# A change to a kernel

A Trainium2 kernel in Tile for eight cores. Each change is traced through the code before it is run; then its result is given, and at the end why.

## The inputs

The reference program's inputs, by name, type and shape, before any split over the cores:

~~~text
x: bfloat16 [8, 128, 64, 64]
L0_conv_off_w: bfloat16 [27, 128, 3, 3]
L0_conv_off_b: bfloat16 [27]
L0_conv_w: bfloat16 [128, 128, 3, 3]
L0_conv_b: bfloat16 [128]
L0_conv_gamma: bfloat16 [128]
L0_conv_beta: bfloat16 [128]
L1_conv_gate_w: bfloat16 [4, 128]
L1_conv_gate_b: bfloat16 [4]
L1_conv_gate_bias: bfloat16 [4]
L1_conv_expert_w: bfloat16 [4, 128, 128, 3, 3]
L1_conv_expert_b: bfloat16 [4, 128]
L1_conv_shared_w: bfloat16 [128, 128, 3, 3]
L1_conv_shared_b: bfloat16 [128]
~~~

## The kernel

This version passes the check below.

~~~python
from itertools import chain
import ml_dtypes
import numpy as np
import concourse.bass as bass
from concourse import mybir
from concourse.kernels.custom_comms.operand import get_peer_info
from concourse.libnrt import ArmIdentity
BF = mybir.dt.bfloat16
F32 = mybir.dt.float32
ALU = mybir.AluOpType
ACTF = mybir.ActivationFunctionType
AX = mybir.AxisListType
H = W = 64
C = 128
NT = 11
PW = 72
PH = 70
KJ = 216
GROUPS = [list(range(8))]
def input_shard_spec():
    return {"x": (("core_a", "core_b", "hbm"), None, None, None)}
ARM_PA = {a.logical: a.pa for a in (ArmIdentity(k, n=128) for k in range(128))}
def to_root(logical):
    return get_peer_info(ARM_PA[logical], ARM_PA[logical - logical % 8])
def fview(t, off, dims):
    return bass.AP(t.tensor, t.offset + off, [t.ap[0], *dims])
class Balance:
    def __init__(self, nc):
        self.nc, self.v, self.a = nc, 0.0, 0.0
    def on(self, which, out, in_, n):
        if which:
            self.a += n * 0.834 + 60
            self.nc.scalar.activation(out=out, in_=in_, func=ACTF.Copy)
        else:
            self.v += n * 1.042 + 70
            self.nc.vector.tensor_copy(out=out, in_=in_)
    def copy(self, out, in_, n, bias=None, rate=1.042):
        nc = self.nc
        cv, ca = n * rate + 70, n * 0.834 + (150 if bias is not None else 60)
        if self.v + cv <= self.a + ca:
            self.v += cv
            if bias is None:
                nc.vector.tensor_copy(out=out, in_=in_)
            else:
                nc.vector.tensor_scalar(out=out, in0=in_, scalar1=bias, scalar2=None, op0=ALU.add)
        else:
            self.a += ca
            if bias is None:
                nc.scalar.activation(out=out, in_=in_, func=ACTF.Copy)
            else:
                nc.scalar.activation(out=out, in_=in_, func=ACTF.Identity, bias=bias)
def kernel(tc, ins, outs):
    nc = tc.nc
    x_in = ins["x"]
    out = outs[0]
    ve, sc, gp, pe, sy = nc.vector, nc.scalar, nc.gpsimd, nc.tensor, nc.sync
    bal = Balance(nc)
    OFF = 67
    ident_np = np.eye(128, dtype=np.float32)
    grp_np = np.kron(np.eye(32, dtype=np.float32), np.full((4, 4), 0.25, np.float32))
    big_np = np.zeros((128, OFF + 128), np.float32)
    shf_np = np.zeros((128, 128), np.float32)
    prm_np = np.zeros((128, 128), np.float32)
    ind_np = np.zeros((128, 2), np.float32)
    for g in range(4):
        for dy in range(5):
            for dx in range(5):
                big_np[32 * g + dy * 5 + dx, OFF + 12 * dy + dx] = 1.0
        for k in range(9):
            shf_np[32 * g + 18 + k, 32 * g + k] = 1.0
            prm_np[2 * k, 32 * g + k] = 1.0
            prm_np[2 * k + 1, 32 * g + 9 + k] = 1.0
            prm_np[18 + k, 32 * g + 18 + k] = 1.0
            ind_np[32 * g + 9 + k, 0] = 1.0
        ind_np[32 * g:32 * g + 18, 1] = 1.0
    tri_np = np.zeros((128, 4, 4), np.float32)
    for i in range(4):
        tri_np[:, i, :i] = -1e-38
    dd_np = np.tile(2.0 - np.arange(5, dtype=np.float32), (128, 1))
    eps_np = np.zeros((128, 2), np.float32)
    eps_np[:, 1] = 1e-5 / 0.75
    f32_np = np.concatenate([grp_np * 0.75, ind_np, tri_np.reshape(128, 16), dd_np, eps_np], axis=1)
    avg_np = np.concatenate([grp_np, ident_np], axis=1) / 4096.0
    bf_np = np.concatenate([ident_np, big_np, shf_np, prm_np, avg_np], axis=1).astype(ml_dtypes.bfloat16)
    gen_np = np.full((128, 13 + 531), -1e6, np.float32)
    for a in range(10):
        for b in range(12):
            gen_np[12 * a + b, 0:7] = [3.0 - a - 10 * i for i in range(7)]
            gen_np[12 * a + b, 7:13] = [3.0 - b - 12 * j for j in range(6)]
    gen_np[:, 13:277] = np.tile(np.repeat(np.arange(4), 6), NT)
    gen_np[:, 277:541] = (6 * np.arange(NT)[:, None, None] + np.arange(6) + np.zeros((4, 1))).reshape(-1)
    gen_np[:, 541:544] = [-1, 0, 1]
    gen_d = nc.inline_tensor(np.ascontiguousarray(gen_np), name="consts_gen")
    f32_d = nc.inline_tensor(np.ascontiguousarray(f32_np), name="consts_f32")
    bf_d = nc.inline_tensor(np.ascontiguousarray(bf_np), name="consts_bf")
    with (
        tc.sbuf_pool(name="cst", bufs=1) as cst,
        tc.sbuf_pool(name="wk", bufs=1) as wk,
        tc.tile_pool(name="dr", bufs=1, space=bass.MemoryType.DRAM) as dr,
    ):
        s1_cm = tc.sbuf_pool(name="s1", bufs=1)
        s1 = s1_cm.__enter__()
        xb = cst.tile([128, H * W], BF, name="xb")
        xsrc = x_in.rearrange("b c h w -> (b c) (h w)")
        for i in range(4):
            sy.dma_start(out=xb[:, i * 1024:(i + 1) * 1024], in_=xsrc[:, i * 1024:(i + 1) * 1024])
        cf = cst.tile([128, f32_np.shape[1]], F32, name="cf")
        sy.dma_start(out=cf[:], in_=f32_d[:, :])
        cb = cst.tile([128, bf_np.shape[1]], BF, name="cb")
        sy.dma_start(out=cb[:], in_=bf_d[:, :])
        offw_raw = s1.tile([27, C * 9], BF, name="offw_raw")
        sy.dma_start(out=offw_raw[:], in_=ins["L0_conv_off_w"].rearrange("o c h w -> o (c h w)"))
        xr = [s1.tile([128, 18, 68], BF, name="xr%d" % i) for i in range(4)]
        w0_raw = s1.tile([128, C * 9], BF, name="w0_raw")
        for i in range(4):
            r0, r1 = max(16 * i - 1, 0), min(16 * i + 17, 64)
            f0 = r0 - 16 * i + 1
            sy.dma_start(out=xr[i][:, f0:f0 + r1 - r0, 1:65], in_=xsrc[:, r0 * 64:r1 * 64].rearrange("p (h w) -> p h w", w=64))
            if i == 1:
                sy.dma_start(out=w0_raw[:], in_=ins["L0_conv_w"].rearrange("o c h w -> o (c h w)"))
        offb = s1.tile([27, 1], BF, name="offb")
        rows = s1.tile([12, 128], BF, name="rows")
        with nc.allow_non_contiguous_dma(reason="small vectors"):
            gp.dma_start(out=offb[:], in_=ins["L0_conv_off_b"].rearrange("(p o) -> p o", o=1))
        for j, k in enumerate(["L0_conv_b", "L0_conv_gamma", "L0_conv_beta", "L1_conv_shared_b"]):
            sy.dma_start(out=rows[j:j + 1, :], in_=ins[k].rearrange("(o p) -> o p", o=1))
        sy.dma_start(out=rows[4:8, :], in_=ins["L1_conv_expert_b"][:, :])
        sy.dma_start(out=rows[8:12, :], in_=ins["L1_conv_gate_w"][:, :])
        ident = cb[:, 0:128]
        big = cb[:, 128:256 + OFF]
        shf = cb[:, 256 + OFF:384 + OFF]
        prm = cb[0:27, 384 + OFF:512 + OFF]
        avg = cb[:, 512 + OFF:768 + OFF]
        grp = cf[:, 0:128]
        ind = cf[:, 128:129]
        offrow = cf[:, 129:130]
        tri = cf[:, 130:146].rearrange("p (i j) -> p i j", i=4)
        dd = cf[:, 146:151]
        epsr = cf[:, 151:153]
        late_w = cst.tile([128, 5, C * 9], BF, name="ew_raw")
        gb = cst.tile([128, 8], BF, name="gb")
        nhalf = cst.tile([128, 1], F32, name="nhalf")
        ve.memset(nhalf[:], -0.5)
        onesr = cst.tile([1, 128], BF, name="onesr")
        ve.memset(onesr[:], 1.0)
        allst = cst.tile([128, 9, 4], F32, name="allst")
        ve.memset(allst[:, 8, 0:3], 0.0)
        ve.memset(allst[:, 8, 3:4], 8e-5)
        gam8 = cst.tile([128, 1], F32, name="gam8")
        gbf = cst.tile([128, 8], F32, name="gbf")
        xs = s1.tile([128, NT, PH, 12], BF, name="xs")
        ve.memset(xs[:, :, 0:3, :], 0.0)
        ve.memset(xs[:, :, 67:70, :], 0.0)
        ve.memset(xs[:, 0, 3:67, 0:3], 0.0)
        ve.memset(xs[:, 10, 3:67, 7:12], 0.0)
        hbcs = []
        for i in range(2):
            hb = s1.tile([128, 2, 9, 264], BF, name="hbc%d" % i)
            gp.memset(hb[:].rearrange("p a k f -> p (a k f)").bitcast(mybir.dt.uint32), 0)
            hbcs.append(hb)
        warm = wk.tile([128, 1], F32, name="warm")
        sc.activation(out=warm[:], in_=nhalf[:], func=ACTF.Sigmoid)
        offw = s1.tile([128, 9, 32], BF, name="offw")
        offw_r = s1.tile([128, 9, 32], BF, name="offw_r")
        wsum_o = s1.tile([128, 32], F32, name="wsum_o")
        w0 = s1.tile([128, 9, 128], BF, name="w0")
        strips = s1.tile([120, 7, NT, 128], BF, name="strips")
        y66 = cst.tile([128, H, 66], BF, name="y66")
        sm = cst.tile([128, 12], F32, name="sm")
        ob = cst.tile([128, 6], F32, name="obias")
        epsc = cst.tile([128, 4], F32, name="epsc")
        ve.memset(epsc[:], 0.0)
        ve.memset(epsc[:, 3:4], 1e-5 / 128)
        psb_cm = tc.psum_pool(name="psb", bufs=4)
        psb = psb_cm.__enter__()
        if True:
            stats = wk.tile([128, 6, 6], F32, name="stats")
            sst = wk.tile([128, 2, 2], F32, name="sst")
            agm = wk.tile([128, 10], F32, name="agm")
            junk = s1.tile([128, 512], BF, name="junk")
            nmr = wk.tile([128, 1], F32, name="nmr")
            m, nm, r, mx = agm[:, 3:4], agm[:, 5:6], agm[:, 7:8], agm[:, 8:9]
            X, XS = xb[:], xs[:]
            pt = psb.tile([128, 2, 512], F32, name="pt", tag="b2")
            gps = psb.tile([128, 2, 512], F32, name="gps", tag="b2")
            def warm_pe(n):
                for _ in range(n):
                    pe.matmul(pt[:, 1, :], lhsT=xb[:, 0:128], rhs=xb[:, 0:512], start=True, stop=True)
            def warm_main(n):
                pw = psm["m"].tile([128, 512], F32, name="pwm", tag="f")
                for _ in range(n):
                    pe.matmul(pw[:], lhsT=ident, rhs=xb[:, 0:512], start=True, stop=True)
            def borders(eng, Q):
                x0 = xr[Q][:, 0, :]
                if Q in (0, 3):
                    eng.tensor_copy(out=xr[Q][:, 17 * (Q == 3), :], in_=m.to_broadcast([128, 68]))
                eng.tensor_copy(out=fview(x0, 0, [[68, 18]]), in_=m.to_broadcast([128, 18]))
                eng.tensor_copy(out=fview(x0, 65, [[68, 18], [1, 3]]), in_=fview(m, 0, [[0, 18], [0, 3]]))
            def statistics():
                for i, ch in enumerate((0, 1, 2, 3, 4, 6)):
                    ve.bn_stats(out=stats[:, i, :], in_=xb[:, ch * 512:(ch + 1) * 512])
                for i, ch in enumerate((5, 7)):
                    src = xb[:, ch * 512:(ch + 1) * 512]
                    sc.activation(out=junk[:], in_=src, func=ACTF.Copy, scale=1.0 / 3072, accum_out=sst[:, i, 0:1])
                    sc.activation(out=junk[:], in_=src, func=ACTF.Square, scale=3072.0 ** -0.5, accum_out=sst[:, i, 1:2])
                for k in range(9):
                    pe.matmul(pt[:, 0, 32 * k:32 * k + 32], lhsT=fview(offw_raw[:], k, [[9, 128]]), rhs=prm[:, 0:32], start=True, stop=True)
                sc.activation(out=offw[:], in_=pt[:, 0, 0:288].rearrange("p (k m) -> p k m", m=32), func=ACTF.Copy)
                ve.bn_aggr(out=agm[:, 0:2], in_=stats[:])
                ve.scalar_tensor_tensor(out=mx, in0=sst[:, 0, 0:1], scalar=sst[:, 1, 0:1], in1=agm[:, 0:1], op0=ALU.add, op1=ALU.add)
                ve.scalar_tensor_tensor(out=agm[:, 2:3], in0=sst[:, 0, 1:2], scalar=sst[:, 1, 1:2], in1=agm[:, 1:2], op0=ALU.add, op1=ALU.add)
                ve.scalar_tensor_tensor(out=agm[:, 9:10], in0=agm[:, 0:1], scalar=agm[:, 0:1], in1=agm[:, 2:3], op0=ALU.mult, op1=ALU.add)
                ps = gps[:, 0, 0:2]
                pe.matmul(ps, lhsT=grp, rhs=epsr, start=True, stop=False, skip_group_check=True)
                pe.matmul(ps, lhsT=grp, rhs=agm[:, 8:10], start=False, stop=True, skip_group_check=True)
                pe.matmul(gps[:, 1, 0:1], lhsT=prm, rhs=offb[:], start=True, stop=False, skip_group_check=True)
                warm_pe(4)
                ve.tensor_copy(out=agm[:, 3:5], in_=ps)
                ve.tensor_scalar(out=nm, in0=m, scalar1=-1.0, scalar2=None, op0=ALU.mult)
                ve.scalar_tensor_tensor(out=agm[:, 6:7], in0=m, scalar=nm, in1=agm[:, 4:5], op0=ALU.mult, op1=ALU.add)
                gp.tensor_tensor(out=r, in0=agm[:, 6:7], in1=nhalf[:], op=ALU.pow)
                borders(ve, 0)
                ve.tensor_scalar(out=offw_r[:], in0=offw[:], scalar1=r, scalar2=None, op0=ALU.mult)
                ve.tensor_tensor(out=nmr[:], in0=nm, in1=r, op=ALU.mult)
                ve.tensor_reduce(out=wsum_o[:], in_=offw_r[:].rearrange("p k m -> p m k"), axis=AX.X, op=ALU.add)
            def offset_bias():
                for g in range(4):
                    pe.matmul(gps[32 * g:32 * g + 32, 1, 0:1], lhsT=wsum_o[:], rhs=nm, start=False, stop=True, tile_position=(0, 32 * g), skip_group_check=True)
                ve.tensor_copy(out=ob[:, 5:6], in_=gps[:, 1, 0:1])
                ve.tensor_scalar(out=ob[:, 0:5], in0=dd, scalar1=ob[:, 5:6], scalar2=None, op0=ALU.add)
            def small_vectors():
                pt = psb.tile([128, 16], F32, name="prw", tag="b2")
                pe.matmul(pt[:, 0:12], lhsT=rows[:], rhs=ident[0:12, 0:12], start=True, stop=True)
                sc.activation(out=sm[:], in_=pt[:, 0:12], func=ACTF.Copy)
                gp.tensor_scalar(out=gam8[:], in0=sm[:, 1:2], scalar1=8.0 ** 0.5, scalar2=None, op0=ALU.mult)
            def gn_apply(r0, r1):
                nr = r1 - r0
                def rng(eng, t0, t1, c0, c1):
                    n = t1 - t0
                    src = fview(X, r0 * 64 + 6 * t0 - 3 + c0, [[6, n], [64, nr], [1, c1 - c0]])
                    dst = fview(XS, t0 * PH * 12 + (r0 + 3) * 12 + c0, [[PH * 12, n], [12, nr], [1, c1 - c0]])
                    if eng is sc:
                        sc.activation(out=dst, in_=src, func=ACTF.Identity, scale=r, bias=nmr[:])
                    else:
                        eng.tensor_scalar(out=dst, in0=src, scalar1=m, scalar2=r, op0=ALU.subtract, op1=ALU.mult)
                rng(ve, 0, 1, 3, 12)
                rng(sc, 7, 10, 0, 12)
                rng(ve, 1, 7, 0, 12)
                rng(ve, 10, 11, 0, 7)
            def conv_weights():
                for k3 in range(2):
                    pt = psb.tile([128, 1, 1024], BF, name="ptw", tag="b2")
                    for kk in range(5 - k3):
                        pe.transpose(pt[:, 0, kk * 128:kk * 128 + 128], fview(w0_raw[:], 5 * k3 + kk, [[9, 128]]), ident)
                    sc.activation(out=w0[:, 5 * k3:5 + 4 * k3, :], in_=pt[:, 0, 0:(5 - k3) * 128].rearrange("p (k o) -> p k o", o=128), func=ACTF.Copy)
            flag = wk.tile([128, 4], F32, name="flag")
            ld = {}
            frow = wk.tile([1, 128], F32, name="frow")
            over = wk.tile([1, 1], mybir.dt.int32, name="over")
            ccs = {}
            oct_ = {}
            def offconv(Q):
                pa = psm["m"].tile([128, 512], F32, name="pa", tag="b", bufs=7)[:, 0:264] if psm else psb.tile([128, 264], F32, name="pa", tag="b2")[:]
                for k in range(9):
                    ky, kx = divmod(k, 3)
                    for g in range(4):
                        rhs = fview(xr[Q][:, 0, :], (4 * g + ky) * 68 + kx, [[68, 4], [1, 6], [6, NT]])
                        pe.matmul(pa[32 * g:32 * g + 32, :], lhsT=offw_r[:, k, :], rhs=rhs,
                                  start=(k == 0), stop=(k == 8), tile_position=(0, 32 * g))
                    if (Q, k) == (0, 4):
                        offset_bias()
                oct_[Q] = pa
            hts = {}
            hds = {}
            def hats_act(Q):
                pa = oct_[Q]
                sg = s1.tile([128, 264], BF, name="sg", bufs=2)
                sc.activation(out=sg[:], in_=pa, func=ACTF.Sigmoid, bias=ob[:, 5:6])
                ab = s1.tile([128, 5, 264], BF, name="ab", bufs=2)
                for d in range(5):
                    sc.activation(out=ab[:, d, :], in_=pa, func=ACTF.Abs, bias=ob[:, d:d + 1])
                hts[Q] = sg, ab
                bal.a += 2200
            def hats_pe(Q):
                sg, ab = hts[Q]
                pm = psm["m"].tile([128, 512], F32, name="pm", tag="b", bufs=7)[:, 0:264] if psm else psb.tile([128, 264], F32, name="pm", tag="b2")[:]
                pe.matmul(pm, lhsT=shf, rhs=sg[:], start=True, stop=True)
                hts[Q] = pm, ab
            def hats_mask(Q):
                pm, ab = hts[Q]
                mk = s1.tile([128, 264], BF, name="mk", bufs=2)
                ve.tensor_scalar(out=mk[:], in0=pm, scalar1=ind, scalar2=None, op0=ALU.add)
                hts[Q] = mk, ab
                bal.v += 400
            def hats_dve(Q, eng=None):
                eng = eng or ve
                mk, ab = hts[Q]
                hb = s1.tile([128, 5, 264], BF, name="hb", bufs=2)
                hm = s1.tile([128, 5, 264], BF, name="hm", bufs=2)
                for d0, d1 in (((0, 2), (2, 4), (4, 5)) if Q == 0 else ((0, 5),)):
                    eng.tensor_scalar(out=hb[:, d0:d1, :], in0=ab[:, d0:d1, :], scalar1=1.0, scalar2=1.0, op0=ALU.min, op1=ALU.subtract)
                    eng.tensor_tensor(out=hm[:, d0:d1, :], in0=hb[:, d0:d1, :], in1=mk[:].unsqueeze(1).to_broadcast([128, d1 - d0, 264]), op=ALU.mult)
                hd = dr.tile([5, 128, 264], BF, name="hd%d" % Q)
                if Q == 0:
                    for g in range(4):
                        (gp if g % 2 == 0 else sy).dma_start(out=hd[:, 32 * g:32 * g + 18, :].rearrange("d r f -> r d f"), in_=hm[32 * g:32 * g + 18, :, :])
                else:
                    sy.dma_start(out=hd[:, 0:114, :].rearrange("d r f -> r d f"), in_=hm[0:114, :, :])
                hds[Q] = hd
            def hats_read(Q):
                hd = hds[Q]
                hbc = hbcs[Q % 2]
                for g in range(4):
                    for ax in range(2):
                        r0 = 32 * g + 9 * ax
                        src = hd[:, r0:r0 + 9, :].rearrange("d k f -> d (k f)")
                        src = (src.unsqueeze(1) if ax == 0 else src.unsqueeze(0)).to_broadcast([5, 5, 2376])
                        (gp if Q == 0 and ax == 1 else sy).dma_start(out=hbc[32 * g:32 * g + 25, ax, :, :].rearrange("p k f -> p (k f)"), in_=src)
            def hats_flag(Q):
                ve.tensor_reduce(out=flag[:, Q:Q + 1], in_=hts[Q][1][:, 2, :], axis=AX.X, op=ALU.max)
                bal.v += 400
            def cmul(Q, eng, p0=0, p1=128):
                hbc = hbcs[Q % 2]
                if p0 == 0:
                    ccs[Q] = s1.tile([128, 9, 264], BF, name="cc", bufs=2)
                for k in range(0, 9, 3):
                    eng.tensor_tensor(out=ccs[Q][p0:p1, k:k + 3, :], in0=hbc[p0:p1, 0, k:k + 3, :], in1=hbc[p0:p1, 1, k:k + 3, :], op=ALU.mult)
            def late_transposes(i, part):
                t0, t1 = ((0, 6), (6, NT))[part]
                pt = psm["m"].tile([120, 1024], BF, name="ptl", tag="b", bufs=7)
                for t in range(t0, t1):
                    pe.transpose(pt[:, (t - t0) * 128:(t - t0) * 128 + 128], xs[:, t, 10 * i:10 * i + 10, :].rearrange("p a b -> p (a b)"), ident)
                n = (t1 - t0) * 128
                bal.copy(strips[:, i, t0:t1, :], pt[:, 0:n].rearrange("p (t c) -> p t c", c=128), n, rate=0.53)
            tps = {}
            psm = {}
            def transposes(i, part=None):
                if part != 1:
                    tps[i] = pt = psb.tile([120, 2, 1024], BF, name="ptx", tag="b2")
                    for t in range(NT):
                        pe.transpose(pt[:, t // 6, t % 6 * 128:t % 6 * 128 + 128], xs[:, t, 10 * i:10 * i + 10, :].rearrange("p a b -> p (a b)"), ident)
                if part != 0:
                    pt = tps[i]
                    bal.copy(strips[:, i, 0:6, :], pt[:, 0, 0:768].rearrange("p (t c) -> p t c", c=128), 768, rate=0.53)
                    bal.copy(strips[:, i, 6:11, :], pt[:, 1, 0:640].rearrange("p (t c) -> p t c", c=128), 640, rate=0.53)
            ww = {}
            PAIRS = [((0, 1), (1, 0)), ((0, 2), (1, 1)), ((0, 3), (1, 2)), ((1, 3), (2, 2)), ((0, 0), (2, 3)), ((2, 0), (2, 1))]
            def expand(Q, gs=range(4)):
                if Q not in ww:
                    ww[Q] = s1.tile([128, 4, KJ, NT], BF, name="ww", bufs=2)
                w = ww[Q]
                c = ccs[Q]
                for pair in PAIRS:
                    pbs = {g: psm["m"].tile([128, 512], F32, name="pe%d" % g, tag="b", bufs=7) for g in gs}
                    (y0, j0), (y1, j1) = pair
                    runs = [pair] if y0 + j0 == y1 + j1 else [(p,) for p in pair]
                    for run_ in runs:
                        ky, jy = run_[0]
                        row = pair.index(run_[0])
                        n = len(run_)
                        for s_x in range(8):
                            kxs = [k for k in range(3) if 0 <= s_x - k <= 5]
                            kx, jx, nx = kxs[0], s_x - kxs[0], len(kxs)
                            S = 12 * (ky + jy) + s_x
                            for g in gs:
                                P = slice(32 * g, 32 * g + 25)
                                rhs = fview(c[P, 0, :], (3 * ky + kx) * 264 + (6 * jy + jx) * 11, [[3 * 264 - 66, n], [264 - 11, nx], [1, 11]])
                                o = fview(pbs[g][:], row * 198 + kx * 66 + jx * 11, [[198, n], [55, nx], [1, 11]])
                                pe.matmul(o, lhsT=big[P, OFF - S:OFF - S + 128], rhs=rhs, start=True, stop=True, tile_position=(32 * g, 0))
                    i0, i1 = y0 * 4 + j0, y1 * 4 + j1
                    for g in gs:
                        oap = fview(w[:, g, 0, :], i0 * 198, [[(i1 - i0) * 198, 2], [1, 198]])
                        bal.copy(oap, pbs[g][:, 0:396].rearrange("p (r f) -> p r f", r=2), 396)
                    yield
            bst = wk.tile([128, 10, 6], F32, name="bst")
            vals = {}
            xwins = {}
            def windows(ty):
                i, a = divmod(4 * ty, 10)
                if a == 0:
                    xwins[ty] = strips[:, i, :, :]
                else:
                    xw = s1.tile([120, NT, 128], BF, name="xw", bufs=6)
                    sy.dma_start(out=xw[0:120 - 12 * a, :, :], in_=strips[12 * a:120, i, :, :])
                    sy.dma_start(out=xw[120 - 12 * a:120, :, :], in_=strips[0:12 * a, i + 1, :, :])
                    xwins[ty] = xw[:]
            def sample(pr):
                w = ww[pr // 2]
                val = s1.tile([128, 22, KJ], BF, name="val", bufs=2)
                vals[pr] = val
                for t0 in range(0, 22, 2):
                    pv = psm["m"].tile([128, 512], F32, name="pv", tag="b", bufs=7)
                    for u in range(2):
                        t = t0 + u
                        g, tx = divmod(t, 11)
                        pe.matmul(pv[:, u * KJ:u * KJ + KJ], lhsT=xwins[2 * pr + g][:, tx, :],
                                  rhs=w[0:120, pr % 2 * 2 + g, :, tx], start=True, stop=True)
                    bal.copy(val[:, t0:t0 + 2, :].rearrange("p t f -> p (t f)"), pv[:, 0:2 * KJ], 2 * KJ)
                    yield
            def conv0(pr, u):
                val = vals[pr]
                ty = 2 * pr + u
                last = (pr, u) == (7, 1)
                pf = psm["m"].tile([128, NT, 4, 6], F32, name="pf", tag="b", bufs=7) if last else psm["m"].tile([128, NT, 4, 6], F32, name="pf", tag="f")
                if last:
                    pe.matmul(pf[:], lhsT=rows[0:1, :], rhs=onesr[:, 0:1].to_broadcast([1, 264]), start=True, stop=False)
                for k in range(9):
                    ky, kx = divmod(k, 3)
                    rhs = fview(val[:, 11 * u, :], ky * 72 + kx * 6, [[KJ, NT], [18, 4], [1, 6]])
                    pe.matmul(pf[:], lhsT=w0[:, k, :], rhs=rhs, start=(k == 0 and not last), stop=(k == 8))
                    if k < 8:
                        yield
                dst = y66[:, 4 * ty:4 * ty + 4, :].rearrange("p jy (t jx) -> p jy t jx", jx=6)
                src = pf[:].rearrange("p t jy jx -> p jy t jx")
                if last:
                    ve.bn_stats(out=bst[:, 8, :], in_=pf[:, 0:10, :, :].rearrange("p t jy jx -> p (t jy jx)"))
                    ve.bn_stats(out=bst[:, 9, :], in_=pf[:, 10, :, 0:4])
                    sc.activation(out=dst, in_=src, func=ACTF.Copy)
                else:
                    bal.copy(dst, src, 264, bias=sm[:, 0:1])
                    if pr == 7:
                        ve.bn_stats(out=bst[:, 7, :], in_=y66[:, 4 * ty:4 * ty + 4, 0:64])
                    elif u == 1:
                        ve.bn_stats(out=bst[:, pr, :], in_=y66[:, 8 * pr:8 * pr + 8, 0:64])
                        bal.v += 600
                yield
            EXTRA = {
                (0, 0): [lambda: hats_dve(2), lambda: windows(2), lambda: windows(3), lambda: hats_read(2)],
                (0, 3): [lambda: hats_dve(3)],
                (1, 3): [lambda: hats_flag(2), lambda: hats_flag(3)],
                (1, 2): [lambda: gn_apply(37, 47)],
                (2, 2): [lambda: gn_apply(47, 57)],
                (3, 2): [lambda: gn_apply(57, 64)],
                (0, 4): [lambda: late_transposes(3, 0)],
                (0, 5): [lambda: cmul(2, gp)],
                (1, 1): [lambda: hats_read(3), lambda: late_transposes(3, 1)],
                (1, 5): [lambda: late_transposes(4, 0)],
                (2, 1): [lambda: late_transposes(4, 1)],
                (2, 4): [lambda: late_transposes(5, 0), lambda: cmul(3, gp), lambda: load_late()],
                (3, 1): [lambda: late_transposes(5, 1)],
                (3, 4): [lambda: late_transposes(6, 0)],
                (4, 1): [lambda: late_transposes(6, 1)],
                (3, 0): [lambda: range_check()],
                (3, 5): [lambda: ve.tensor_reduce(out=over[:], in_=frow[:], axis=AX.X, op=ALU.max)],
                (4, 4): [lambda: gp.tensor_copy(out=gbf[:], in_=gb[:])],
                (5, 0): [lambda: ld.update(over=nc.values_load(over[0:1, 0:1], skip_runtime_bounds_check_because="only compared with zero"))],
                (7, 2): [lambda: tc.mark_branch_hint_location("general", hint="LikelyTaken")],
            }
            def load_late():
                gp.dma_start(out=late_w[:, 0:4, :], in_=ins["L1_conv_expert_w"].rearrange("e o c h w -> o e (c h w)"))
                gp.dma_start(out=late_w[:, 4, :], in_=ins["L1_conv_shared_w"].rearrange("o c h w -> o (c h w)"))
                gp.dma_start(out=gb[:, 0:4], in_=ins["L1_conv_gate_b"][:].partition_broadcast(128))
                gp.dma_start(out=gb[:, 4:8], in_=ins["L1_conv_gate_bias"][:].partition_broadcast(128))
            def range_check():
                fm = wk.tile([128, 2], F32, name="fm")
                ve.tensor_reduce(out=fm[:, 0:1], in_=flag[:], axis=AX.X, op=ALU.max)
                ve.scalar_tensor_tensor(out=fm[:, 1:2], in0=fm[:, 0:1], scalar=2.0, in1=offrow, op0=ALU.is_ge, op1=ALU.mult)
                with nc.allow_non_contiguous_dma(reason="one word a partition"):
                    sy.dma_start(out=frow[:], in_=fm[:, 1:2])
            def general_path():
                gcm = tc.psum_pool(name="psg", bufs=1)
                psg = gcm.__enter__()
                gc = s1.tile([128, 13 + 531], F32, name="gc", tag="val", bufs=2)
                sy.dma_start(out=gc[:], in_=gen_d[:, :])
                co = s1.tile([128, 5, 264], F32, name="co", tag="val", bufs=2)
                hw = s1.tile([128, 13 + 14, 264], BF, name="hw", tag="ww", bufs=2)
                vk = s1.tile([128, 2, 264], BF, name="vk", tag="hb", bufs=2)
                with tc.For_i(0, 64, 4) as r0:
                    ve.memset(co[:, 3, :], 0.0)
                    with tc.For_i(0, 3, 1) as ky:
                        with tc.For_i(0, 3, 1) as kx:
                            pq = [psg.tile([128, NT, 4, 6], F32, name="gq%d" % a) for a in range(3)]
                            for a in range(3):
                                for n in range(9):
                                    ny, nx = divmod(n, 3)
                                    pe.matmul(pq[a][:], lhsT=offw[:, n, bass.ds(kx + ky * 3 + 9 * a, 1)].to_broadcast([128, 128]),
                                              rhs=xs[:, :, bass.ds(r0 + (ny + 2), 4), nx + 2:nx + 8], start=(n == 0), stop=False)
                                row = kx + ky * 3 + 18 if a == 2 else kx * 2 + ky * 6 + a
                                pe.matmul(pq[a][:], lhsT=offb[:, 0:1].to_broadcast([27, 128]), rhs=ident[0:27, bass.ds(row, 1)].to_broadcast([27, 264]), start=False, stop=True)
                            for a in range(2):
                                ve.scalar_tensor_tensor(out=co[:, a, :], in0=pq[a][:].rearrange("p t a b -> p (t a b)"), scalar=gc[:, bass.ds((ky, kx)[a] + 541, 1)],
                                                        in1=gc[:, 13 + 264 * a:277 + 264 * a], op0=ALU.add, op1=ALU.add)
                            sc.activation(out=co[:, 2, :], in_=pq[2][:].rearrange("p t a b -> p (t a b)"), func=ACTF.Sigmoid)
                            for i in range(13):
                                sc.activation(out=hw[:, i, :], in_=co[:, i // 7, :], func=ACTF.Abs, bias=gc[:, i:i + 1])
                            ve.tensor_scalar(out=hw[:, 0:13, :], in0=hw[:, 0:13, :], scalar1=1.0, scalar2=1.0, op0=ALU.min, op1=ALU.subtract)
                            ve.memset(co[:, 4, :], 0.0)
                            with tc.For_i(0, 6, 1) as j:
                                pv = psg.tile([128, 264], F32, name="gpv")
                                prd = hw[:, 13:20, :]
                                ve.tensor_tensor(out=prd, in0=hw[:, 0:7, :], in1=hw[:, bass.ds(j + 7, 1), :].to_broadcast([128, 7, 264]), op=ALU.mult)
                                for i in range(7):
                                    pe.matmul(pv[:], lhsT=strips[:, i, bass.ds(j * 2, 1), :].rearrange("p a c -> p (a c)"), rhs=prd[0:120, i, :], start=(i == 0), stop=(i == 6))
                                ve.tensor_tensor(out=co[:, 4, :], in0=co[:, 4, :], in1=pv[:], op=ALU.add)
                            ve.tensor_tensor(out=vk[:, 0, :], in0=co[:, 4, :], in1=co[:, 2, :], op=ALU.mult)
                            pf = psg.tile([128, 264], F32, name="gpf")
                            pe.matmul(pf[:], lhsT=w0[:, bass.ds(kx + ky * 3, 1), :].rearrange("p a o -> p (a o)"), rhs=vk[:, 0, :], start=True, stop=True)
                            ve.tensor_tensor(out=co[:, 3, :], in0=co[:, 3, :], in1=pf[:], op=ALU.add)
                    ve.tensor_scalar(out=y66[:, bass.ds(r0, 4), :].rearrange("p jy (t jx) -> p jy t jx", jx=6),
                                     in0=co[:, 3, :].rearrange("p (t jy jx) -> p jy t jx", jy=4, jx=6), scalar1=sm[:, 0:1], scalar2=None, op0=ALU.add)
                    ve.tensor_scalar(out=gc[:, 0:7], in0=gc[:, 0:7], scalar1=4.0, scalar2=None, op0=ALU.add)
                for i in range(10):
                    r0, r1 = (8 * i, 8 * i + 8) if i < 7 else (4 * i + 28, 4 * i + 32) if i == 7 else (2 * i + 44, 2 * i + 46)
                    ve.bn_stats(out=bst[:, i, :], in_=y66[:, r0:r1, 0:64])
                gcm.__exit__(None, None, None)
            def take(gen, n):
                for _ in range(n):
                    next(gen, None)
            ET = mybir.EngineType
            none = iter(())
            with tc.manual_schedule(engines={ET.PE, ET.Activation, ET.DVE, ET.SP, ET.Pool}):
                warm_pe(4)
                statistics()
                gn_apply(0, 18)
                for Q in range(1, 4):
                    borders(gp, Q)
                offconv(0)
                gn_apply(18, 37)
                hats_act(0)
                transposes(0, 0)
                hats_pe(0)
                hats_mask(0)
                hats_dve(0)
                hats_read(0)
                hats_flag(0)
                transposes(0, 1)
                offconv(1)
                conv_weights()
                hats_act(1)
                transposes(1)
                hats_pe(1)
                hats_mask(1)
                hats_dve(1)
                windows(0)
                windows(1)
                hats_read(1)
                hats_flag(1)
                transposes(2)
                offconv(2)
                hats_act(2)
                hats_pe(2)
                hats_mask(2)
                offconv(3)
                small_vectors()
                hats_act(3)
                hats_pe(3)
                cmul(0, ve, 0, 64)
                hats_mask(3)
                cmul(0, gp, 64, 128)
                cmul(1, gp)
                bal.v, bal.a = 0, 1000
                psb_cm.__exit__(None, None, None)
                psm_cm = tc.psum_pool(name="psm", bufs=1, reuse_waits="tile")
                psm["m"] = psm_cm.__enter__()
                ex = expand(0, (0, 1))
                warm_main(4)
                for i in range(6):
                    take(ex, 1)
                    warm_main(1)
                cv = none
                for pr in range(8):
                    Q = pr // 2
                    if pr < 2:
                        ex = expand(pr, range(4) if pr else (2, 3))
                    elif pr % 2 == 0:
                        ex = expand(Q + 1) if Q < 3 else none
                    smp = sample(pr)
                    cv1, cv = cv, conv0(pr, 0)
                    for i in range(6):
                        if i == 3:
                            for ty in (2 * pr + 4, 2 * pr + 5):
                                if ty < 16:
                                    windows(ty)
                        if pr < 2 or i in ((3, 5), (0, 1, 3, 5))[pr % 2]:
                            take(ex, 1)
                        take(smp, 2)
                        if pr == 0 and i < 4:
                            warm_main(1)
                        take(cv1, (3, 3, 9, 0, 0, 0)[i])
                        take(cv, (0, 0, 0, 0, 4, 6)[i])
                        for f in EXTRA.get((pr, i), ()):
                            f()
                    cv = chain(cv, conv0(pr, 1))
                take(cv, 18)
                warm_main(4)
                psm_cm.__exit__(None, None, None)
            outside = ld["over"]
            with tc.If(outside != 0, label="general", preferred_fallthrough_block=True):
                general_path()
        s1_cm.__exit__(None, None, None)
        ew_raw = late_w
        s2_cm = tc.sbuf_pool(name="s2", bufs=1, reuse_waits="tile")
        s2 = s2_cm.__enter__()
        ps3_cm = tc.psum_pool(name="ps3", bufs=1, reuse_waits="tile")
        ps3 = ps3_cm.__enter__()
        loc = wk.tile([128, 4], F32, name="loc")
        ve.bn_aggr(out=loc[:, 0:2], in_=bst[:])
        ve.tensor_scalar(out=loc[:, 2:3], in0=loc[:, 0:1], scalar1=-0.125, scalar2=None, op0=ALU.mult)
        ve.scalar_tensor_tensor(out=loc[:, 3:4], in0=loc[:, 0:1], scalar=loc[:, 0:1], in1=loc[:, 1:2], op0=ALU.mult, op1=ALU.add)
        with tc.collective(replica_groups=GROUPS, shared_outs=[allst[:, 0:8, :]], sems=1) as col:
            (recv,) = col.sems
            inc = col.remote_dma_broadcast_einops(allst[:, 0:8, :], loc[:], remote_sem=recv, repeat="R p f -> S p R f")
            col.wait_inc(recv, inc, acquire=[allst[:, 0:8, :]])
        tot = wk.tile([128, 4], F32, name="tot")
        ve.tensor_reduce(out=tot[:], in_=allst[:].rearrange("p r f -> p f r"), axis=AX.X, op=ALU.add)
        bn = wk.tile([128, 4], F32, name="bn")
        ve.scalar_tensor_tensor(out=bn[:, 0:1], in0=tot[:, 0:1], scalar=tot[:, 2:3], in1=tot[:, 3:4], op0=ALU.mult, op1=ALU.add)
        gp.tensor_tensor(out=bn[:, 1:2], in0=bn[:, 0:1], in1=nhalf[:], op=ALU.pow)
        ve.tensor_tensor(out=bn[:, 2:3], in0=bn[:, 1:2], in1=gam8[:], op=ALU.mult)
        ve.scalar_tensor_tensor(out=bn[:, 3:4], in0=bn[:, 2:3], scalar=tot[:, 2:3], in1=sm[:, 2:3], op0=ALU.mult, op1=ALU.add)
        xp = s2.tile([128, 66, 66], BF, name="xp")
        sq = s2.tile([128, H, W], BF, name="sq")
        rl = s2.tile([128, H, W], BF, name="rl")
        xb3 = xb[:].rearrange("p (h w) -> p h w", w=64)
        wf = s2.tile([128, 9, 128], BF, name="wf")
        pws = [ps3.tile([128, 3, 128], F32, name="pwf%d" % k3) for k3 in range(3)]
        pg = ps3.tile([128, 4], F32, name="pg")
        pst = ps3.tile([128, 128], F32, name="pst")
        pmn = ps3.tile([128, 129], F32, name="pmn", tag="misc")
        gm = wk.tile([128, 8], F32, name="gm2")
        grpb, idb = avg[:, 0:128], avg[:, 128:256]
        def x1_in(i, n=1):
            return xp[:, 1 + 8 * i:1 + 8 * (i + n), 1:65]
        def relu(eng, i, n=1):
            yin, o = y66[:, 8 * i:8 * (i + n), 0:64], rl[:, 8 * i:8 * (i + n), :]
            if eng is sc:
                sc.activation(out=o, in_=yin, func=ACTF.Relu, scale=bn[:, 2:3], bias=bn[:, 3:4])
            else:
                eng.tensor_scalar(out=o, in0=yin, scalar1=bn[:, 2:3], scalar2=bn[:, 3:4], op0=ALU.mult, op1=ALU.add)
        def clamp(eng, i):
            o = rl[:, 8 * i:8 * i + 8, :]
            eng.tensor_scalar(out=o, in0=o, scalar1=0.0, scalar2=None, op0=ALU.max)
        def add(eng, i):
            eng.tensor_tensor(out=x1_in(i), in0=rl[:, 8 * i:8 * i + 8, :], in1=xb3[:, 8 * i:8 * i + 8, :], op=ALU.add)
        def mean_part(i, first=False, last=False):
            for j in range(4):
                pe.matmul(pmn[:, 0:128], lhsT=idb, rhs=rl[:, 8 * i + 2 * j:8 * i + 2 * j + 2, :], start=first and j == 0, stop=last and j == 3)
        warm_n = [0]
        def keep_warm(n, rhs=None):
            pw = ps3.tile([128, 512], F32, name="pwarm%d" % warm_n[0], tag="pc", bufs=2)
            warm_n[0] += 1
            rhs = sq[:, 0:4, :] if rhs is None else rhs
            for _ in range(n):
                pe.matmul(pw[:, 0:rhs.free_size()], lhsT=grpb, rhs=rhs, start=True, stop=True)
        def square(eng, i, n=1):
            o = sq[:, 8 * i:8 * (i + n), :]
            if eng is sc:
                sc.activation(out=o, in_=x1_in(i, n), func=ACTF.Square)
            else:
                eng.tensor_tensor(out=o, in0=x1_in(i, n), in1=x1_in(i, n), op=ALU.mult)
        def square_sum(i, first=False, last=False):
            for j in range(4):
                pe.matmul(pst[:], lhsT=grpb, rhs=sq[:, 8 * i + 2 * j:8 * i + 2 * j + 2, :], start=first and j == 0, stop=last and j == 3)
        ET = mybir.EngineType
        with tc.manual_schedule(engines={ET.PE, ET.Activation, ET.DVE, ET.Pool}):
            for k in range(9):
                pe.matmul(pws[k // 3][:, k % 3, :], lhsT=fview(ew_raw[:, 4, :], k, [[9, 128]]), rhs=ident,
                          start=(k % 3 == 0), stop=False, skip_group_check=True)
            pe.matmul(pg[:], lhsT=onesr[:], rhs=gb[0:1, 0:4], start=True, stop=False)
            keep_warm(3, xb[:, 0:512])
            relu(sc, 0)
            relu(ve, 7)
            relu(ve, 6)
            clamp(ve, 7)
            clamp(ve, 6)
            relu(sc, 1, 2)
            relu(sc, 3, 2)
            relu(sc, 5)
            add(ve, 7)
            add(ve, 6)
            add(gp, 1)
            add(ve, 0)
            square(ve, 7)
            add(ve, 2)
            square(ve, 6)
            add(gp, 3)
            add(ve, 4)
            square(ve, 0)
            add(ve, 5)
            square(sc, 2)
            square(sc, 4)
            mean_part(0, first=True)
            keep_warm(1, xb[:, 0:512])
            for i in (7, 6, 1, 2):
                mean_part(i)
            square_sum(7, first=True)
            mean_part(3)
            mean_part(4)
            square_sum(6)
            mean_part(5, last=True)
            ve.tensor_reduce(out=gm[:, 0:1], in_=pmn[:, 0:128], axis=AX.X, op=ALU.add)
            square_sum(0)
            square_sum(2)
            square(ve, 1)
            ve.scalar_tensor_tensor(out=gm[:, 1:2], in0=gm[:, 0:1], scalar=4.0 / 3.0, in1=mx, op0=ALU.mult, op1=ALU.add)
            square_sum(4)
            pe.matmul(pmn[:, 128:129], lhsT=grp, rhs=gm[:, 1:2], start=True, stop=True)
            square_sum(1)
            square(sc, 3)
            square(ve, 5)
            ve.tensor_copy(out=gm[:, 2:3], in_=pmn[:, 128:129])
            ve.tensor_scalar(out=gm[:, 3:4], in0=pmn[:, 128:129], scalar1=-1.0 / 128, scalar2=None, op0=ALU.mult)
            square_sum(3)
            square_sum(5, last=True)
            keep_warm(6)
            ve.scalar_tensor_tensor(out=gm[:, 5:6], in0=gm[:, 2:3], scalar=gm[:, 3:4], in1=epsc[:, 3:4], op0=ALU.mult, op1=ALU.add)
            ve.tensor_scalar(out=gm[:, 4:5], in0=gm[:, 2:3], scalar1=-1.0, scalar2=None, op0=ALU.mult)
            ve.scalar_tensor_tensor(out=rl[:, 0:2, :].rearrange("p h w -> p (h w)"), in0=pst[:], scalar=gm[:, 5:6], in1=ident, op0=ALU.add, op1=ALU.bypass, accum_out=gm[:, 6:7])
            gp.tensor_tensor(out=gm[:, 7:8], in0=gm[:, 6:7], in1=nhalf[:], op=ALU.pow)
            m, nm, r = gm[:, 2:3], gm[:, 4:5], gm[:, 7:8]
            cen = wk.tile([128, 1], F32, name="cen")
            ve.tensor_scalar(out=cen[:], in0=gm[:, 1:2], scalar1=0.75, scalar2=m, op0=ALU.mult, op1=ALU.subtract)
            cgw = wk.tile([128, 4], F32, name="cgw")
            ve.tensor_scalar(out=cgw[:], in0=sm[:, 8:12], scalar1=cen[:], scalar2=None, op0=ALU.mult)
            pe.matmul(pg[:], lhsT=r.to_broadcast([128, 128]), rhs=cgw[:], start=False, stop=True)
            keep_warm(15)
            mhl = wk.tile([128, 2], BF, name="mhl")
            gp.tensor_copy(out=mhl[:, 0:1], in_=nm)
            gp.tensor_tensor(out=mhl[:, 1:2], in0=nm, in1=mhl[:, 0:1], op=ALU.subtract)
            gp.tensor_copy(out=fview(xp[:, 0, :], 0, [[65 * 66, 2], [1, 66]]), in_=fview(m, 0, [[0, 2], [0, 66]]))
            gp.tensor_copy(out=fview(xp[:, 0, :], 66, [[66, 64], [65, 2]]), in_=fview(m, 0, [[0, 64], [0, 2]]))
            sco = wk.tile([128, 4], F32, name="sco")
            sc.activation(out=sco[:], in_=pg[:], func=ACTF.Sigmoid)
            bia = wk.tile([128, 4], F32, name="bia")
            ve.tensor_tensor(out=bia[:], in0=sco[:], in1=gbf[:, 4:8], op=ALU.add)
            g1 = wk.tile([128, 4, 4], F32, name="g1")
            ve.tensor_tensor(out=g1[:], in0=bia[:].unsqueeze(1).to_broadcast([128, 4, 4]),
                             in1=bia[:].unsqueeze(2).to_broadcast([128, 4, 4]), op=ALU.subtract)
            ve.tensor_tensor(out=g1[:], in0=g1[:], in1=tri, op=ALU.is_gt)
            rank = wk.tile([128, 4], F32, name="rank")
            ve.tensor_reduce(out=rank[:], in_=g1[:], axis=AX.X, op=ALU.add)
            wsel = wk.tile([128, 4], F32, name="wsel")
            wsum = wk.tile([128, 2], F32, name="wsum")
            ve.scalar_tensor_tensor(out=wsel[:], in0=rank[:], scalar=2.0, in1=sco[:], op0=ALU.is_lt, op1=ALU.mult, accum_out=wsum[:, 0:1])
            ve.reciprocal(out=wsum[:, 1:2], in_=wsum[:, 0:1])
            wid = wk.tile([128, 4, 128], BF, name="wid")
            for e in (3, 0, 2, 1):
                if e in (0, 2, 1):
                    ve.tensor_scalar(out=wid[:, e, :], in0=ident, scalar1=wsel[:, e:e + 1], scalar2=wsum[:, 1:2], op0=ALU.mult, op1=ALU.mult)
                else:
                    gp.tensor_scalar(out=wid[:, e, :], in0=ident, scalar1=wsel[:, e:e + 1], scalar2=wsum[:, 1:2], op0=ALU.mult, op1=ALU.mult)
            for k3 in range(3):
                for e in (0, 2, 1, 3):
                    for kk in range(3):
                        k = 3 * k3 + kk
                        pe.matmul(pws[k3][:, kk, :], lhsT=fview(ew_raw[:, e, :], k, [[9, 128]]), rhs=wid[:, e, :],
                                  start=False, stop=(e == 3), skip_group_check=True)
                if k3 == 1:
                    ve.tensor_scalar(out=wf[:, 3 * k3:3 * k3 + 3, :], in0=pws[k3][:], scalar1=r, scalar2=None, op0=ALU.mult)
                else:
                    sc.activation(out=wf[:, 3 * k3:3 * k3 + 3, :], in_=pws[k3][:], func=ACTF.Copy, scale=r)
            tb = wk.tile([128, 4], F32, name="tb")
            bias = wk.tile([128, 4], F32, name="bias")
            ve.tensor_tensor(out=tb[:], in0=wsel[:], in1=sm[:, 4:8], op=ALU.mult)
            ve.tensor_reduce(out=bias[:, 0:1], in_=tb[:], axis=AX.X, op=ALU.add)
            ve.scalar_tensor_tensor(out=bias[:, 1:2], in0=bias[:, 0:1], scalar=wsum[:, 1:2], in1=sm[:, 3:4], op0=ALU.mult, op1=ALU.add)
        pb_ = ps3.tile([128, 2], F32, name="pb_", tag="misc")
        outf = out.rearrange("b c h w -> c b (h w)")
        ev = s2.tile([128, 8, H * W], BF, name="ev")
        oc = s2.tile([128, H * W], BF, name="oc")
        SENDS = tuple((r0, 4) for r0 in range(0, 40, 4)) + tuple((r0, 8) for r0 in range(40, 64, 8))
        with tc.collective(replica_groups=GROUPS, shared_outs=[ev[:]], sems=len(SENDS)) as col:
            def rows_out(r0, n):
                pc = ps3.tile([128, 8, 64], F32, name="pc", bufs=2)
                for k in range(9):
                    ky, kx = divmod(k, 3)
                    if r0 == 0 and k == 6:
                        for k_ in range(9):
                            pe.matmul(pb_[:], lhsT=wf[:, k_, :], rhs=mhl[:], start=(k_ == 0), stop=(k_ == 8))
                        ve.scalar_tensor_tensor(out=bias[:, 2:3], in0=pb_[:, 0:1], scalar=bias[:, 1:2], in1=bias[:, 1:2], op0=ALU.add, op1=ALU.bypass)
                        ve.tensor_tensor(out=bias[:, 3:4], in0=pb_[:, 1:2], in1=bias[:, 2:3], op=ALU.add)
                    pe.matmul(pc[:, 0:n, :], lhsT=wf[:, k, :], rhs=xp[:, r0 + ky:r0 + ky + n, kx:kx + 64], start=(k == 0), stop=(k == 8))
                ve.scalar_tensor_tensor(out=oc[:, r0 * 64:(r0 + n) * 64].rearrange("p (h w) -> p h w", w=64), in0=pc[:, 0:n, :], scalar=bias[:, 3:4],
                                        in1=xp[:, 1 + r0:1 + r0 + n, 1:65], op0=ALU.add, op1=ALU.add)
            rows_out(*SENDS[0])
            for si, (r0, nr) in enumerate(SENDS):
                own = SENDS[si + 1:si + 2]
                for span in own:
                    rows_out(*span)
                px = slice(r0 * 64, (r0 + nr) * 64)
                for arm in tc.SwitchCoreId([mybir.EngineType.Pool, mybir.EngineType.SP], n=128):
                    rank_ = arm.logical % 8
                    root = arm.logical - rank_
                    if rank_ == 0:
                        total = sum(bin(to_root(root + q).peer_dma_mask).count("1") for q in range(1, 8))
                        for o0, on in (SENDS[0:1] if si == 0 else ()) + own:
                            sy.dma_start(out=outf[:, 0, o0 * 64:(o0 + on) * 64], in_=oc[:, o0 * 64:(o0 + on) * 64])
                        if si == 0:
                            col.wait_entry_barrier(synchronizes=[ev[:]])
                        col.wait_inc(col.sems[si], total, acquire=[ev[:, :, px]])
                        sy.dma_start(out=outf[:, 1:8, px], in_=ev[:, 1:8, px])
                    else:
                        peer = to_root(arm.logical)
                        col.remote_dma(ev[:, rank_, px], oc[:, px], remote_sem=col.sems[si], pid=peer.peer_pid,
                                       routing_id=peer.peer_routing_id, dma_engine_mask=peer.peer_dma_mask)
        ps3_cm.__exit__(None, None, None)
        s2_cm.__exit__(None, None, None)
~~~

## The check

Each version is built for the chip and then run in the instruction-level simulator with its race detector on. The run must end, and the outputs must be finite and agree with the reference within bounds. A version can fail by a data race, a semaphore race, a deadlock, NaN or inf, wrong values, a read of memory that it has not written, or a refusal by the build. The simulator fills memory that was never written with NaN and refuses most reads of bytes that still belong to an earlier tile. Tile gives a tile its slot at its first write; tiles of one tag take their slots in the order in which the code first writes them, while other ready work may be reordered; a deadlock over slots is found when the kernel is built.

## Change 1, to the kernel above

~~~diff
--- before.py
+++ after.py
@@ -186,8 +186,8 @@
             def warm_pe(n):
                 for _ in range(n):
                     pe.matmul(pt[:, 1, :], lhsT=xb[:, 0:128], rhs=xb[:, 0:512], start=True, stop=True)
-            def warm_main(n):
-                pw = psm["m"].tile([128, 512], F32, name="pwm", tag="f")
+            def warm_main(n, **tag):
+                pw = psm["m"].tile([128, 512], F32, name="pwm", **(tag or {"tag": "f"}))
                 for _ in range(n):
                     pe.matmul(pw[:], lhsT=ident, rhs=xb[:, 0:512], start=True, stop=True)
             def borders(eng, Q):
@@ -247,6 +247,8 @@
                 rng(sc, 7, 10, 0, 12)
                 rng(ve, 1, 7, 0, 12)
                 rng(ve, 10, 11, 0, 7)
+                bal.v += nr * 50 + 300
+                bal.a += nr * 38 + 180
             def conv_weights():
                 for k3 in range(2):
                     pt = psb.tile([128, 1, 1024], BF, name="ptw", tag="b2")
@@ -307,6 +309,7 @@
                 else:
                     sy.dma_start(out=hd[:, 0:114, :].rearrange("d r f -> r d f"), in_=hm[0:114, :, :])
                 hds[Q] = hd
+                bal.v += 1200
             def hats_read(Q):
                 hd = hds[Q]
                 hbc = hbcs[Q % 2]
@@ -576,6 +579,8 @@
                         take(smp, 2)
                         if pr == 0 and i < 4:
                             warm_main(1)
+                        elif (pr, i) in ((1, 5), (2, 0)):
+                            warm_main(1, tag="b", bufs=7)
                         take(cv1, (3, 3, 9, 0, 0, 0)[i])
                         take(cv, (0, 0, 0, 0, 4, 6)[i])
                         for f in EXTRA.get((pr, i), ()):
~~~

### Trace

1. The hunks in order:
- `warm_main(n, **tag)` passes keywords to `psm["m"].tile`, else `{"tag": "f"}`.
- `gn_apply` adds `nr * 50 + 300` to `bal.v` and `nr * 38 + 180` to `bal.a`.
- `hats_dve` adds 1200 to `bal.v`.
- At (pr, i) = (1, 5) and (2, 0), `warm_main(1, tag="b", bufs=7)` adds one matmul into a tag-"b" bank. No semaphore, index or SBUF shape is edited.

2. Keywords. `**tag` collects `{"tag": "b", "bufs": 7}`, or `{}` for the old callers, and `{}` is falsy, so they get `{"tag": "f"}` as before. The pool default is `bufs=1`; "b" is declared with 7 elsewhere, and 7 agrees.

3. PSUM space. `pwm` is [128, 512] F32, 2 KiB per partition, one bank. Tag "b" already holds such tiles in 7 slots and "f" one: 7 + 1 = 8 banks, unchanged. `ptl` at 1024 bf16 is also 2 KiB, so the slot size stays.

4. Operands of the new matmul. `lhsT=ident` is `cb[:, 0:128]`, `rhs=xb[:, 0:512]`; both are bf16, loaded by DMA at the start, never overwritten in this phase. Output is 512 fp32 columns, one bank, `start=True`. Nothing reads `pwm`, so its finite sums reach no output.

5. Can the extra "b" tile starve the slots? At (1, 5) the preceding calls are `take(ex, 1)` and `take(smp, 2)`. In `expand` four `pbs` are written and all four copied before `yield`; in `sample` each `pv` is written and copied before `yield`. Sampling has 11 trips (t0 = 0..20), so the i = 5 call makes the eleventh, then ends. No "b" tile awaits a reader later in the code when `pwm` is taken. At (2, 0), two `pv` tiles have just been issued with their copies, after `take(ex, 1)`. `i in (3, 5)` is the even-pr expand rule from pr = 2 on, so pr = 2, i = 0 has no expand. PE waits at most on copies issued earlier in program order.

6. The one "b" tile held across yields is `pf` in conv0(7, 1), reached by the final `take(cv, 18)`, long after both new tiles. No cycle forms there.

7. Does the new `start=True` harm an open accumulation? At (2, 0), `cv1` is the pending chain whose `pf` has tag "f"; at (1, 5) `pf` of conv0(1, 0) is open in "f" too. The skill's PSUM page says `first_mm` clears only the bank holding the output. `pwm` lies in a "b" bank, so "f" keeps its bits.

8. What if a successor takes the slot of unread `pwm`? At (1, 5) the next "b" user is `late_transposes(4, 0)`, also on PE. The TensorE page says matmuls start and complete in program order. `pwm` uses the full array, so the exception for different row tiles in one bank does not concern it with a full-height transpose. Later `expand` matmuls start fresh with `start=True`. A successor's own readers wait on its own writes.

9. Balance arithmetic, early part. Before, at `transposes(0, 1)`: v = 800, a = 2200, both copies on DVE. Now v = 800 + 1200 + 1250 + 1200 = 4450 and a = 2200 + 864 + 902 = 3966. First copy: 4450 + 477 = 4927 against 3966 + 700.5 = 4666.5, so ScalarE. Second: 4450 + 409 = 4859 against 4666.5 + 594 = 5260, so DVE. Do two engines now meet in one bank? `pt[:, 0]` and `pt[:, 1]` are 1024 bf16 each, exactly one bank apiece, so they read different banks.

10. Later, `bal.v, bal.a = 0, 1000` resets; then `hats_dve(2)` at (0, 0), `hats_dve(3)` at (0, 3) and `gn_apply` at (1, 2), (2, 2), (3, 2) push copies towards ScalarE. Each `copy` branch is legal either way: PSUM input, SBUF bf16 output, bias `sm[:, 0:1]` written by `small_vectors` beforehand. Each "b" tile is drained by one engine. Values differ at most in rounding.

11. Does moving a copy to the other engine create a cycle? Every dependency still points backwards in the code: ScalarE's strips copy waits on `transposes(0, 0)`, already issued; `windows` follows it. Tile derives semaphores from the traced accesses, so `windows` DMAs wait on both writers.

12. Weighing: the riskiest new access is the unread `pwm` in a "b" slot; `yield` after each copy plus the separate "f" bank closes it. The forecast is a pass, the remaining doubt lying in the pool's handling of the reassigned engines under `reuse_waits="tile"`.

Verdict before the run: it passes the check (chance of passing: 93 in 100).

### Result

The version passed the check.

## Why change 1 passed

A near version deadlocked:

~~~text
concourse.bass_interp.DeadlockException: Deadlock detected!
Tile pwm_1381 (needed by I-1382, InstMatmult from kernel.py::192) is waiting for a slot of tag 'f' of pool 'psm' (bufs=1); all of that tag's slots are held by pf_1300.
If the tiles on a line above must be live at the same time, raise bufs= for their tag or give some of them another tag.
Core 0, ins I-1383, InstMatmult from kernel.py::413 deadlocked waiting for instruction I-1382, InstMatmult from kernel.py::192 to start in instruction I-1383
Core 0, ins I-1384, InstMatmult from kernel.py::413 deadlocked waiting for instruction I-1383, InstMatmult from kernel.py::413 to start in instruction I-1384
[cut]
~~~

From that version to this one:

~~~diff
--- before.py
+++ after.py
@@ -187,6 +187,6 @@
                 for _ in range(n):
                     pe.matmul(pt[:, 1, :], lhsT=xb[:, 0:128], rhs=xb[:, 0:512], start=True, stop=True)
-            def warm_main(n):
-                pw = psm["m"].tile([128, 512], F32, name="pwm", tag="f")
+            def warm_main(n, **tag):
+                pw = psm["m"].tile([128, 512], F32, name="pwm", **(tag or {"tag": "f"}))
                 for _ in range(n):
                     pe.matmul(pw[:], lhsT=ident, rhs=xb[:, 0:512], start=True, stop=True)
@@ -578,6 +578,8 @@
                             take(ex, 1)
                         take(smp, 2)
-                        if (pr == 0 and i < 4) or (pr, i) in ((1, 5), (2, 0)):
+                        if pr == 0 and i < 4:
                             warm_main(1)
+                        elif (pr, i) in ((1, 5), (2, 0)):
+                            warm_main(1, tag="b", bufs=7)
                         take(cv1, (3, 3, 9, 0, 0, 0)[i])
                         take(cv, (0, 0, 0, 0, 4, 6)[i])
~~~

The riskiest place is the new matmul at (pr, i) = (1, 5). There `take(cv, ...)` has already run four steps of `conv0(1, 0)` at i = 4, so its `pf`, in tag "f", is open: matmuls k = 0 to 3 are issued, and the rest come from `take(cv, 6)` after `warm_main`. Tag "f" has one slot, because the pool `psm` is built with `bufs=1`.

The near version called `warm_main(1)` there, so `pwm` asked for "f". Its message says so: `pwm_1381` waits for tag 'f', held by `pf_1300`, and the following matmuls wait for I-1382 to start. Only `conv0` makes `pf` tiles, and of the two added warm-ups only the one at (1, 5) meets an open `pf`, so `pf_1300` is that of `conv0(1, 0)`. The line 413 matmuls, which are `conv0`'s, are its remaining ones. The matmuls that would free `pf` stand behind the warm-up on PE: a cycle.

`warm_main(1, tag="b", bufs=7)` breaks it. Around that point every "b" tile is written and copied out before its generator yields, or within one call in `late_transposes`, so no reader of a "b" tile lies behind the new matmul.

The rule, one tag's tiles taken in code order from a fixed number of slots, comes from the message and from what "The check" states of Tile. Tile found the cycle while building, so the near version gives no program for a chip.

The trace in hindsight. The forecast was right. Step 5 decided it: no "b" tile waits for a reader that comes after the new matmul.

Step 5 is false in "two `pv` tiles have just been issued with their copies, after `take(ex, 1)`" for (2, 0): pr = 2 takes `ex` only at i = 3 and 5, as its next sentence admits.

Step 7 is false in "open in "f" too" as to (2, 0): `conv0(1, 0)` needs nine steps and gets 4 + 6 by the end of (1, 5), and `conv0(1, 1)` starts only with `take(cv1, 3)`, after the warm-up. Only (1, 5) has an open `pf`.

Step 10 is false in "Each "b" tile is drained by one engine" as to the last `pf`, of `conv0(7, 1)`: it has tag "b", and DVE's two `bn_stats` and ScalarE's `activation` all read it. The change does not touch those reads.

The counts in step 9 hold. The run settles, for the simulator, the doubt in step 12 about the reassigned engines.

To carry over. When a filler matmul is added between steps of interleaved generators, find which tile of its tag is still open at that exact step. If that tag has one slot and the open tile's remaining matmuls come later on the same engine, and `tc.manual_schedule` fixes that engine's order, the build deadlocks.
